# A change to a kernel

A Trainium2 kernel in raw Bass. Each change is traced through the code before it is run; then its result is given, and at the end why.

## The inputs

From the reference program:

~~~python
kernel_name = 'mk_seq_postln_d2_jaxref_r8_15b184'
~~~

The reference program's inputs, by name, type and shape:

~~~text
L0_attn_x: float32 [4, 1024, 128]
L0_attn_Wqkv: float32 [384, 128]
L0_attn_Wout: float32 [128, 128]
L0_ffn_Wg: float32 [8, 128]
L0_ffn_W1: float32 [8, 256, 128]
L0_ffn_W2: float32 [8, 256, 128]
L0_ffn_W3: float32 [8, 128, 256]
L1_attn_w_qkv: float32 [384, 128]
L1_attn_w_out: float32 [128, 128]
L1_attn_b_out: float32 [128]
L1_ffn_rW1: float32 [128, 256]
L1_ffn_rb1: float32 [256]
L1_ffn_rW2: float32 [256, 4]
L1_ffn_rb2: float32 [4]
L1_ffn_We1: float32 [4, 128, 512]
L1_ffn_be1: float32 [4, 512]
L1_ffn_We2: float32 [4, 512, 128]
L1_ffn_be2: float32 [4, 128]
~~~

## The kernel

This version passes the check below. Parts that the changes do not touch are left out, as marked.

~~~python
from contextlib import ExitStack
import numpy as np
import concourse.bass as bass
from concourse import mybir
ALU = mybir.AluOpType
ACT = mybir.ActivationFunctionType
AXX = mybir.AxisListType.X
F32 = mybir.dt.float32
F32R = mybir.dt.float32r
U32 = mybir.dt.uint32
P = 128
B, T, D, H = 4, 1024, 128, 16
DK = D // H
NTOK = B * T
CH = 512
TPC = CH // P
CPB = T // CH
KT = T // P
NT = NTOK // P
HG = 4
G = H // HG
NG = B * G
SLOT = 32
E0, F0 = 8, 256
E1, F1 = 4, 512
NH = E0 * F0 // P
# ... lines 27 to 30 left out
NS = 2
NP = 4
AHEAD = 2
CP = 6
PAIRS = KT * HG
# ... lines 36 to 42 stand in the diff
    HEADS = (0, 2, 1, 3)
    LEAD = 4
    SAVE_PREV, SAVE_0 = 1, 7
    def __init__(self, sem):
# ... lines 47 to 67 left out
        last = {(qc, kt): (kt == self.last_kt[qc], kt) for qc, kt in ends}
        self.blocks_at = [sorted((b for b in ends if ends[b] == n), key=lambda b: (b[0], last[b]))
                          for n in range(self.N)]
        self.V = len(ends)
# ... lines 72 to 90 left out
        self.pv_done = sem("l0_pv_done")
        self.o_saved = sem("l0_o_saved")
        self.o_kept = [sem(f"l0_o_kept{h}") for h in range(CPB)]
# ... lines 94 to 100 left out
    def read_by(self, n):
        k = n if n >= 0 else n + self.N
        return sum(len(b) for b in self.blocks_at[:k + 2]) - (0 if n >= 0 else self.V)
    def values_before(self, i):
        return self.V * i
class Full:
# ... lines 107 to 113 stand in the diff
        self.S = len(self.steps)
        assert self.S % NP == 0 and self.S * PAIRS_STEP == PAIRS
        self.last = [s for s, x in enumerate(self.steps) if x[4]]
        self.E = HG * self.S
        self.gap = HG * (self.last[0] + 1)
# ... lines 119 to 132 left out
        self.pv_done = sem("l1_pv_done")
        self.o_saved = sem("l1_o_saved")
        self.o_kept = [sem(f"l1_o_kept{h}") for h in range(CPB)]
# ... lines 136 to 154 left out
        self.eng, self.sem, self.base, self.n = eng, sem, 0, 0
    def at(self, base):
        self.base, self.n = base, 0
    def link(self, ins, apart=None):
# ... lines 159 to 163 left out
def build_program(nc, d, out):
    with ExitStack() as ctx:
        def sb(name, shape, dt=F32):
            return ctx.enter_context(nc.sbuf_tensor(name, shape, dt))
        def sem(name):
            return ctx.enter_context(nc.semaphore(name))
        with ExitStack() as overlay:
            bank = [overlay.enter_context(nc.psum_tensor(f"bank{i}", [P, CH], F32)) for i in range(4)]
            pair = [overlay.enter_context(nc.psum_tensor(f"hid_pair{i}", [P, 2, CH], F32)) for i in range(2)]
            hbank = [pair[0][:, 0, :], pair[0][:, 1, :], pair[1][:, 0, :], pair[1][:, 1, :]]
        with ExitStack() as overlay:
            causal_o = [overlay.enter_context(nc.psum_tensor(f"causal_o{h}", [P, CH], F32)) for h in range(CPB)]
            triple = [overlay.enter_context(nc.psum_tensor(f"triple{i}", [P, 3, CH], F32)) for i in range(2)]
        with ExitStack() as overlay:
            sbank = [overlay.enter_context(nc.psum_tensor(f"score{i}", [P, CH], F32)) for i in range(SB)]
            full_o = overlay.enter_context(nc.psum_tensor("full_o", [P, CH], F32))
            ring = [overlay.enter_context(nc.psum_tensor(f"max_pair{i}", [P, 2, CH], F32)) for i in range(2)]
        ident = sb("ident", [P, P])
        bound = sb("bound", [P, 2, P])
        iota8 = sb("iota8", [P, E0])
        w_qkv0 = sb("w_qkv0", [P, 3, P])
        w_qkv1 = sb("w_qkv1", [P, 5, P])
# ... lines 186 to 192 stand in the diff
        rb2 = sb("rb2", [P, E1])
        be1 = sb("be1", [P, NH])
        be2 = sb("be2", [P, E1])
        x_tm = sb("x_tm", [P, NT, D])
        v_all = sb("v_all", [P, NT, D])
        o_sb = [sb(f"o_sb{h}", [P, CH]) for h in range(CPB)]
# ... lines 199 to 202 left out
        xt = [sb(f"xt{i}", [P, CH]) for i in range(2)]
# ... lines 204 to 206 left out
        qk_hi = [sb(f"qk_hi{i}", [P, CH]) for i in range(4)]
        qk_lo = [sb(f"qk_lo{i}", [P, CH]) for i in range(4)]
        with ExitStack() as overlay:
            rh = overlay.enter_context(nc.sbuf_tensor("rh", [P, 2, CH], F32))
            hid_lo = [overlay.enter_context(nc.sbuf_tensor(f"hid_lo{i}", [P, CH], F32R)) for i in range(HB)]
            y_tmp = overlay.enter_context(nc.sbuf_tensor("y_tmp", [P, CH], F32))
# ... lines 213 to 216 left out
        rot = [sb(f"rot{i}", [P, CH]) for i in range(4)]
        st6 = sb("st6", [P, 2, TPC, 6])
        mv = sb("mv", [P, 2, TPC, 2])
        rstd = sb("rstd", [P, 2, TPC])
        mhalf = sb("mhalf", [P, TPC])
        euler = sb("euler", [P, TPC * E1])
# ... lines 223 to 226 left out
        lead = sb("lead", [P, TPC])
        e_sm = sb("e_sm", [P, TPC, E1])
        p12 = sb("p12", [P, 2, TPC])
# ... lines 230 to 235 left out
        w_hi = [sb(f"w_hi{k}", [P, NH * P], F32R) for k in range(2)]
        w_lo = [sb(f"w_lo{k}", [P, NH * P], F32R) for k in range(2)]
        with ExitStack() as overlay:
            def osb(name, shape, dt=F32):
                return overlay.enter_context(nc.sbuf_tensor(name, shape, dt))
# ... lines 241 to 248 left out
            with ExitStack() as layer_only:
                probs = [layer_only.enter_context(nc.sbuf_tensor(f"probs{k}", [P, HG, CH], F32)) for k in range(NP)]
        with ExitStack() as overlay:
            x_hi = [osb(f"x_hi{i}", [P, CH], F32R) for i in range(2)]
            x_lo = [osb(f"x_lo{i}", [P, CH], F32R) for i in range(2)]
            ot = osb("ot", [P, CH])
            res = [osb("res0", [P, TPC, D])]
# ... lines 256 to 271 stand in the diff
        k_scr1 = nc.dram_tensor("k_scr1", [B, H, HALVES, T], F32, kind="Internal").ap()
        o_scr = [nc.dram_tensor(f"o_scr{n}", [B, G, P, T], F32, kind="Internal").ap() for n in range(2)]
        rcp_scr = [nc.dram_tensor(f"rcp_scr{n}", [2, P, SUMS], F32, kind="Internal").ap() for n in range(2)]
        gate_scr = nc.dram_tensor("gate_scr", [2, E0, CH], F32, kind="Internal").ap()
# ... lines 276 to 283 left out
        apart = sem("apart")
# ... lines 285 to 288 left out
        layers = [Causal(sem), Full(sem)]
        X_GROUPS = [(0,), (1,), (2, 3), (4, 5, 6, 7)]
        x_group = [k for k, cs in enumerate(X_GROUPS) for c in cs]
        class Stage:
            def __init__(self, n):
# ... lines 294 to 323 left out
                self.x_lower = sem(f"st{n}_x_lower")
                self.s_done = sem(f"st{n}_s_done")
                self.hid_ready = sem(f"st{n}_hid_ready")
                self.y_done = sem(f"st{n}_y_done")
                self.y_saved = sem(f"st{n}_y_saved")
                self.y_turned = sem(f"st{n}_y_turned")
                self.stats = sem(f"st{n}_stats")
                self.rstd = sem(f"st{n}_rstd")
                self.stats2 = sem(f"st{n}_stats2")
                self.rstd2 = sem(f"st{n}_rstd2")
                self.norm2 = sem(f"st{n}_norm2")
# ... lines 335 to 342 stand in the diff
                    self.qk_ready = sem("st1_qk_ready")
                    self.v_ready = sem("st1_v_ready")
                    self.xt2_turned = sem("st1_xt2_turned")
                    self.xt2_ready = sem("st1_xt2_ready")
# ... lines 347 to 354 stand in the diff
        CONSTS = [(bound, "bound"), (iota8, "iota8"), (w_o[0], "w_o0"), (w_o[1], "w_o1")]
        WEIGHTS = [(w_qkv1, "w_qkv1"), (wg, "wg"), (w3, "w3"), (rw1, "rw1"), (rb1, "rb1"), (rw2, "rw2"),
                   (be1, "be1"), (be2, "be2")]
# ... lines 358 to 365 left out
        def pe_slot_scores(pe, L, i, p, n):
# ... lines 367 to 370 left out
            for bk, j, kt, q0, w, off in L.order_of(n):
                r, rows = slot_rows(j)
                last = nc.tensor.matmul(triple[n % 2][:, bk, off:off + w], k_st[p][rows, kt * P:(kt + 1) * P],
# ... lines 374 to 489 left out
        def sp_load_causal(sp, L, i, p, heads=range(HG)):
# ... lines 491 to 795 left out
        def pe_qkv(st, w, x, par):
            for a in range(2):
                nc.tensor.matmul(hbank[2 * par + a], w[:, a, :], x[:, :], start=True, stop=True)
            for t in range(TPC):
                last = nc.tensor.matmul(bank[par][:, t * P:(t + 1) * P], x[:, t * P:(t + 1) * P], w[:, 2, :],
# ... lines 801 to 816 left out
        def sp_store_pair(sp, st, c, b, hh):
            sp.wait_ge(st.halves_lo, 2 * (c + 1))
            sp.wait_ge(st.halves_hi, 2 * (c + 1))
# ... lines 820 to 824 left out
        PAIR = 4 * 16
# ... lines 826 to 832 stand in the diff
        SPC = NH
        GATES_AT, WEIGH_AT = 1, 3
        EARLY = (3, 6, 8, 11)
# ... lines 836 to 843 stand in the diff
        def slice_of(n):
            return slice(n * P, (n + 1) * P)
        def pe_hidden(pe, st, c, par, n, layer):
            pe.wait_ge(st.s_done, c * SPC + n + 1)
# ... lines 848 to 854 stand in the diff
                                            stop=(a == 2))
            last.then_inc(st.h_ready, 1)
        def front_banks(layer, front):
            if layer == 1 and front == 0:
# ... lines 859 to 872 stand in the diff
                if n == pl.x2_turn:
                    pe.wait_ge(st.norm2, back + 1)
                    if front is not None:
                        pe.wait_ge(st.gate_pre, front + 1)
                    pe_turn_tiles(bank[2], x_out).then_inc(st.xt2_turned, 1)
                for k, at in enumerate((pl.q, pl.k)):
                    if n == at:
                        pe.wait_ge(st.xt2_ready, back + 1)
                        if k == 1:
                            pe.wait_ge(st.rot_done, 2 * back + 1)
                        for a in range(2):
                            last = nc.tensor.matmul(bank[2 + a][:, :], w_qkv1[:, 2 * k + a, :], xt2[:, :],
                                                    start=True, stop=True)
                        last.then_inc(st.qk_ready, 1)
                if n == pl.v:
                    pe.wait_ge(st.rot_done, 2 * back + 2)
                    for t in range(TPC):
                        last = nc.tensor.matmul(bank[2][:, slice_of(t)], xt2[:, slice_of(t)], w_qkv1[:, 4, :],
                                                start=True, stop=True)
                    last.then_inc(st.v_ready, 1)
            if front is not None:
                lo, hi = front_banks(layer, front)
                if n == pl.o_proj:
# ... lines 896 to 898 left out
                    for t in range(TPC):
                        last = nc.tensor.matmul(lo[:, slice_of(t)], ot[:, slice_of(t)], w_o[layer][:, :],
# ... lines 901 to 905 left out
                if n == pl.hidden:
                    pe.wait_ge(st.xt_ready, front + 1)
                    pe.wait_ge(st.x_upper, front + 1)
                    if back is not None:
                        pe.wait_ge(st.stats2, back + 1)
                    for f in range(2):
                        last = nc.tensor.matmul((lo, hi)[f], rw1[:, slice_of(f)], xt[0][:, :], start=True,
                                                stop=True)
                    last.then_inc(st.router_h, 1)
# ... lines 915 to 920 stand in the diff
                    else:
                        pe.wait_ge(st.rh_ready, front + 1)
                        for t in range(TPC):
                            for f in range(2):
# ... lines 925 to 950 stand in the diff
            for n in range(SPC):
                pe_beside(pe, st, n, back, front, 1 - par, layer)
                if layer == 1 and n == GATES_AT:
                    pe_turn_gates(pe, st, c)
                lead = n + h_lead[layer]
                if lead < SPC:
# ... lines 957 to 972 stand in the diff
                pe.wait_ge(L.ring_free, PAIRS * NG)
            for n in EARLY_STEPS.get(s, ()):
                pe_beside(pe, st, n, None, 0, 0, 1)
        def pe_end(pe, st, layer):
            if layer == 0:
                for n in range(SPC):
                    pe_beside(pe, st, n, None, 0, 0, layer)
            else:
                pe.wait_ge(st.gate_pre, 1)
# ... lines 982 to 987 left out
            for n in range(SPC):
                pe_beside(pe, st, n, 2 * B - 1, None, 0, layer)
                if layer == 0:
                    pe_pair_beside_back(pe, layers[1], n)
# ... lines 992 to 997 stand in the diff
                if layer == 0 and n in (pl.k, pl.v):
                    a = 0 if n == pl.k else 1
                    act.wait_ge(st.rot_sum, 2 * back + a + 1)
# ... lines 1001 to 1006 stand in the diff
                    nc.scalar.activation(xt[0][:, :], turn_bank(layer, front), ACT.Copy).then_inc(st.xt_ready, 1)
                    nc.scalar.activation(x_hi[par][:, :], turn_bank(layer, front), ACT.Copy).then_inc(st.x_upper, 1)
                if n == pl.hidden:
                    act.wait_ge(st.router_h, front + 1)
# ... lines 1011 to 1020 stand in the diff
            wait_used(act, st.gates_kept, 16 * f)
# ... lines 1022 to 1034 stand in the diff
                                         bias=be1[:, n:n + 1]).then_inc(st.s_done, 1)
                    if n == GATES_AT + 2:
                        act_save_gates(act, st, c)
                m = n - LATE[layer]
                if m >= 0:
# ... lines 1040 to 1048 stand in the diff
                if n == plan[layer].o_turn:
# ... lines 1050 to 1060 stand in the diff
                act_beside(act, st, n, 2 * B - 1, None, 0, layer)
        def dve_stats(c_, x, k, signal):
            for t in range(TPC):
                ins = nc.vector.bn_stats(st6[:, k, t, :], x[:, t, :])
            c_.link(ins, apart)
# ... lines 1066 to 1116 left out
        def dve_beside(dve, st, n, back, front, par, layer):
            pl = plan[layer]
            fc, bc = dve_front[0], dve_back[0]
            if back is not None:
                if n == pl.y_turn:
                    bc.at(back * BACK_LINKS)
                    dve.wait_ge(st.y_turned, back + 1)
                    bc.link(nc.vector.tensor_tensor(res[1][:, :, :], xs[back % 3][:, :, :],
                                                    bank[3][:, :].rearrange("p (t c) -> p t c", c=D), ALU.add))
                    dve_stats(bc, res[1], 1, st.stats2)
                    assert bc.n == BACK_LINKS
                if n == pl.norm2:
                    dve.wait_ge(st.rstd2, back + 1)
                    if layer == 1:
# ... lines 1131 to 1160 stand in the diff
                    dve_rcp(dve, st, front + 1)
                if n == pl.o_proj:
                    fc.at(front * FRONT_LINKS[layer] + layer)
                    dve.wait_ge(st.o_proj, front + 1)
                    dve.sem_inc(apart, 1)
                    fc.link(nc.vector.tensor_tensor(res[0][:, :, :], x_tm[:, bass.ds(front * TPC, TPC), :],
# ... lines 1167 to 1172 left out
                if n == pl.norm:
                    dve.wait_ge(st.rstd, front + 1)
                    dve_normalise(res[0], xs[front % 3], 0).then_inc(st.norm, 1)
                if n == pl.x_turn:
                    if layer == 1 and front == 0:
# ... lines 1178 to 1183 stand in the diff
                if n == pl.router:
                    dve_top2(dve, fc, st, front, layer)
                if n == pl.weigh:
                    dve_weights(dve, fc, st, front, layer)
                if n == pl.weigh + layer:
                    dve_spread(fc, st)
                    assert fc.n == FRONT_LINKS[layer], fc.n
# ... lines 1191 to 1232 stand in the diff
                dve_front[0].link(nc.vector.memset(sc8[:, :, E1:8], -1.0))
            for n in range(SPC):
                dve_beside(dve, st, n, None, 0, 0, layer)
                if layer == 1 and n == plan[1].x_turn:
                    for k in range(2):
                        dve.wait_ge(raw_loaded[k], 32)
                        nc.vector.tensor_copy(w_hi[k][:, :], w_raw[k][:, :]).then_inc(w_upper, 1)
                if n == (plan[0].norm, plan[1].x_turn)[layer]:
                    for k in range(2):
                        dve.wait_ge(w_upper, 2 * layer + k + 1)
                        nc.vector.tensor_tensor(w_lo[k][:, :], w_raw[k][:, :], w_hi[k][:, :].bitcast(F32),
# ... lines 1244 to 1249 stand in the diff
            for u in range(B - 1):
                dve_chunk(dve, st, 2 * u + 1, 1, 2 * u, 2 * u + 2, layer)
# ... lines 1252 to 1260 stand in the diff
                    dve_pair_beside_back(dve, layers[1], n)
        def pool_rstd(pool, pc, wait, sig, k, val):
            pool.wait_ge(wait, val)
# ... lines 1264 to 1276 stand in the diff
                                    ALU.pow).then_inc(st.gate_exp, 1)
        def pool_divide(pool, st, f):
# ... lines 1279 to 1300 stand in the diff
            pool_rstd(pool, pc, st.stats, st.rstd, 0, 1)
            pool_gate_exp(pool, st, 0)
            for c in range(2 * B + 1):
                front = c + 1 < 2 * B
# ... lines 1305 to 1320 stand in the diff
                tiles = slice(c * TPC, (c + 1) * TPC)
                sp.dma_start(x_tm[:, tiles, :], x_tiles[:, tiles, :]).then_inc(st.x_in[x_group[c]], 16)
            st = stages[0]
# ... lines 1324 to 1336 left out
            sp_causal(sp, layers[0])
            st = stages[1]
            def keep_gates(st, c):
                sp.wait_ge(st.gate_t, c + 1)
                sp.dma_start(gate_scr[c % 2, :, :], gate_rows[:, :]).then_inc(st.gates_kept, 16)
# ... lines 1342 to 1351 stand in the diff
                sp_store_halves(sp, st, c, c // 2, c % 2)
                sp.wait_ge(st.stored, STORES * (c + 1))
                sp.wait_ge(st.v_saved, c + 1)
                sp.wait_ge(st.x_kept, c + 1)
                sp.sem_inc(st.done, 1)
# ... lines 1357 to 1408 left out
        def _(act):
            st = stages[0]
            for c in range(2 * B + 1):
# ... lines 1412 to 1414 left out
                if c > 0:
                    par = (c - 1) % 2
                    act.wait_ge(st.qkv_ready, c)
                    for a in range(2):
                        nc.scalar.activation(half_of(c - 1, a, 0)[:, :].bitcast(F32R), hbank[2 * par + a],
                                             ACT.Copy).then_inc(st.halves_hi, 1)
# ... lines 1421 to 1424 left out
            act_end(act, stages[2], 1)
        @block.vector
        def _(dve):
            dve.sem_inc(layers[1].pv_done, NP)
            for layer, st in enumerate(stages[1:]):
# ... lines 1430 to 1436 stand in the diff
            for c in range(2 * B):
                par = c % 2
                dve.wait_ge(st.qkv_ready, c + 1)
                for a in range(2):
                    dve.wait_ge(st.halves_hi, 2 * c + a + 1)
                    nc.vector.tensor_tensor(half_of(c, a, 1)[:, :].bitcast(F32R), hbank[2 * par + a],
                                            half_of(c, a, 0)[:, :], ALU.subtract).then_inc(st.halves_lo, 1)
                nc.vector.tensor_copy(v_all[:, c * TPC:(c + 1) * TPC, :],
                                      bank[par][:, :].rearrange("p (t c) -> p t c", c=D)).then_inc(st.v_saved, 1)
# ... lines 1446 to 1521 left out
~~~

## The check

Each version is built for the chip and then run in the instruction-level simulator with its race detector on. The run must end, and the outputs must be finite and agree with the reference within bounds. A version can fail by a data race, a semaphore race, a deadlock, NaN or inf, wrong values, a read of memory that it has not written, or a refusal by the build. The simulator fills memory that was never written with NaN and refuses most reads of bytes that still belong to an earlier tile.

## Change 1, to the kernel above

~~~diff
--- before.py
+++ after.py
@@ -36,7 +36,7 @@
 PAIRS_STEP = 2
 SB = 3
 HB = 4
-LATE = (0, 2)
+LATE = (2, 2)
 HALVES = 3 * DK
 SUMS = H * CH // P
 class Causal:
@@ -107,7 +107,7 @@
     HEADS = (1, 3, 0, 2)
     TURN_0, TURN_1 = 10, 2
     FIRST = PAIRS - 2 * PAIRS_STEP
-    BESIDE_BACK = {6: (0, 1), 7: (2, 3), 8: (4, 5)}
+    BESIDE_BACK = {1: (0,), 2: (1,), 4: (2, 3), 7: (4,), 8: (5, 6), 9: (7,)}
     def __init__(self, sem):
         self.n = 1
         self.steps = [(qc, kt, qc * CH, CH, kt == KT - 1) for qc in range(CPB) for kt in range(KT)]
@@ -186,7 +186,9 @@
         w_o = [sb(f"w_o{n}", [P, D]) for n in range(2)]
         b_o1 = sb("b_o1", [P, D])
         wg = sb("wg", [P, E0])
-        w3 = sb("w3", [P, NH, P])
+        with ExitStack() as overlay:
+            w3 = overlay.enter_context(nc.sbuf_tensor("w3", [P, NH, P], F32))
+        w3_lo = sb("w3_lo", [P, NH, P], F32R)
         rw1 = sb("rw1", [P, F0])
         rb1 = sb("rb1", [P, 2])
         rw2 = sb("rw2", [P, 2, E1])
@@ -256,16 +258,15 @@
             xs = [osb("xs0", [P, TPC, D])]
             gate_rows = osb("gate_rows", [E0, CH])
             act_s = [osb(f"act_s{i}", [P, CH]) for i in range(2)]
-            with ExitStack() as layer_only:
-                hid_hi = [layer_only.enter_context(nc.sbuf_tensor(f"hid_hi{i}", [P, CH], F32R)) for i in range(HB)]
-            lin_u = [osb(f"lin_u{i}", [P, CH]) for i in range(2)]
-            hid = [osb(f"hid{i}", [P, CH]) for i in range(2)]
+            hid_hi = [osb(f"hid_hi{i}", [P, CH], F32R) for i in range(HB)]
             gate_all = [osb("gate_all0", [P, 2, CH])]
             y_sb = osb("y_sb", [P, CH])
             res.append(osb("res1", [P, TPC, D]))
             xs += [osb(f"xs{i}", [P, TPC, D]) for i in (1, 2)]
             x_out = osb("x_out", [P, TPC, D])
             gate_all += [osb(f"gate_all{k}", [P, 2, CH]) for k in range(1, E0 // 2)]
+            hid = [o_sb[1], osb("hid1", [P, CH])]
+            w3_hi = osb("w3_hi", [P, NH, P], F32R)
         q_scr0 = nc.dram_tensor("q_scr0", [B, P, 2, T], F32, kind="Internal").ap()
         k_scr0 = nc.dram_tensor("k_scr0", [B, H, 2, DK, T], F32, kind="Internal").ap()
         q_scr1 = nc.dram_tensor("q_scr1", [B, H, HALVES, T], F32, kind="Internal").ap()
@@ -335,8 +336,13 @@
                 self.chain = sem(f"st{n}_chain")
                 self.back_chain = sem(f"st{n}_back_chain")
                 self.pool_chain = sem(f"st{n}_pool_chain")
+                self.y_used = sem(f"st{n}_y_used")
+                self.y_sum = sem(f"st{n}_y_sum")
                 if n == 1:
-                    self.u_done = sem("st1_u_done")
+                    self.m_done = sem("st1_m_done")
+                    self.hi_done = sem("st1_hi_done")
+                    self.w3_upper = sem("st1_w3_upper")
+                    self.w3_lower = sem("st1_w3_lower")
                     self.x_kept = sem("st1_x_kept")
                     self.rot_done = sem("st1_rot_done")
                     self.rot_sum = sem("st1_rot_sum")
@@ -347,8 +353,6 @@
                 else:
                     self.rh_ready = sem("st2_rh_ready")
                     self.router_h = sem("st2_router_h")
-                    self.y_used = sem("st2_y_used")
-                    self.y_sum = sem("st2_y_sum")
         stages = [Stage(n) for n in range(3)]
         block = ctx.enter_context(nc.Block())
         FIRST = [(ident, "ident"), (w_qkv0, "w_qkv0")]
@@ -826,7 +830,7 @@
         class Beside:
             pass
         plan = [Beside(), Beside()]
-        for pl, steps in ((plan[0], (2, 4, 6, 7, 8, 9, 1, 1, 3, 4, None, 5, 7, 9)),
+        for pl, steps in ((plan[0], (2, 4, 6, 7, 8, 9, 1, 1, 3, 4, None, 6, 8, 10)),
                           (plan[1], (5, 7, None, None, None, None, 1, 1, 3, 6, 8, 11, 13, None))):
             (pl.y_turn, pl.norm2, pl.x2_turn, pl.q, pl.k, pl.v,
              pl.o_turn, pl.o_proj, pl.norm, pl.x_turn, pl.hidden, pl.router, pl.weigh, pl.g_turn) = steps
@@ -836,8 +840,10 @@
         EARLY_STEPS = {s: [n] for s, n in zip(EARLY, (plan[1].o_proj, plan[1].x_turn, plan[1].hidden, plan[1].router))}
         RH_AT = 8
         n_exp = [E0, E1]
-        h_banks, h_lead = [2, 4], [1, 3]
+        h_banks, h_lead = [2, 4], [3, 3]
         y_bank = [bank[0][:, :], bank[1][:, :]]
+        lower = [[qk_hi[2], qk_hi[3], qk_lo[2], qk_lo[3]], hid_lo]
+        y_part = [o_sb[0], y_tmp]
         def wait_used(eng, signal, count):
             if not isinstance(count, int) or count > 0:
                 eng.wait_ge(signal, count)
@@ -848,7 +854,7 @@
             if n == 0:
                 pe.wait_ge(st.x_lower, c + 1)
             if layer == 0:
-                pe.wait_ge(st.u_done, c * SPC + n + 1)
+                pe.wait_ge(st.m_done, c * SPC + n + 1)
             for k in range(2 if layer == 0 else 1):
                 for a, (w, x) in enumerate(((w_hi[k], x_hi[par]), (w_lo[k], x_hi[par]), (w_hi[k], x_lo[par]))):
                     last = nc.tensor.matmul(hbank[2 * k + n % h_banks[layer]], w[:, slice_of(n)], x[:, :], start=(a == 0),
@@ -859,14 +865,13 @@
                 return hbank[0], hbank[1]
             return bank[2][:, :], bank[3][:, :]
         def turn_bank(layer, front):
-            return front_banks(layer, front)[1 - layer]
+            return front_banks(layer, front)[0]
         def pe_beside(pe, st, n, back, front, par, layer):
             pl = plan[layer]
             if back is not None:
                 if n == pl.y_turn:
                     pe.wait_ge(st.y_saved, back + 2)
-                    if layer == 1:
-                        pe.wait_ge(st.gate_t, min(back + 2, 2 * B))
+                    pe.wait_ge(st.gate_t, min(back + 2, 2 * B))
                     for t in range(TPC):
                         last = nc.tensor.transpose(bank[3][:, slice_of(t)], y_sb[:, slice_of(t)], ident[:, :])
                     last.then_inc(st.y_turned, 1)
@@ -915,6 +920,7 @@
                 if n == pl.router:
                     if layer == 0:
                         pe.wait_ge(st.xt_ready, front + 1)
+                        pe.wait_ge(st.x_upper, front + 1)
                         for t in range(TPC):
                             last = nc.tensor.matmul(lo[:, t * 8:t * 8 + 8], xt[0][:, slice_of(t)], wg[:, :],
                                                     start=True, stop=True)
@@ -925,26 +931,26 @@
                                 last = nc.tensor.matmul(lo[:, t * E1:(t + 1) * E1], rh[:, f, slice_of(t)],
                                                         rw2[:, f, :], start=(f == 0), stop=(f == 1))
                     last.then_inc(st.router_in, 1)
-                if n == pl.g_turn:
+                if n == pl.g_turn and front > 0:
                     pe_turn_gates(pe, st, front)
         def pe_turn_gates(pe, st, f):
             pe.wait_ge(st.gates, f + 1)
             for t in range(TPC):
                 last = nc.tensor.transpose(bank[3][0:E0, slice_of(t)], gts[:, 0, t, :], ident[:, :])
             last.then_inc(st.gates_turned, 1)
-        def pe_product(pe, st, c, n):
-            pe.wait_ge(st.hid_ready, c * SPC + n + 1)
-            nc.tensor.matmul(bank[0][:, :], w3[:, n, :], hid[n % 2][:, :], start=(n == 0),
-                             stop=(n == SPC - 1)).then_inc(st.y_done, 1)
-        def pe_split_product(pe, st, c, n):
-            per = SPC // E1
+        def pe_product(pe, st, c, n, layer):
+            per = SPC // n_exp[layer]
             e, f = n // per, n % per
             if f == 0:
-                wait_used(pe, st.y_used, c * E1 + e - 1)
+                wait_used(pe, st.y_used, c * n_exp[layer] + e - 1)
             pe.wait_ge(st.hid_ready, c * SPC + n + 1)
-            hi, lo = hid_hi[n % HB], hid_lo[n % HB]
-            for a, (w, x) in enumerate(((w_hi[1], hi), (w_lo[1], hi), (w_hi[1], lo))):
-                last = nc.tensor.matmul(y_bank[e % 2], w[:, slice_of(n)], x[:, :], start=(f == 0 and a == 0),
+            hi, lo = hid_hi[n % HB][:, :], lower[layer][n % HB][:, :].bitcast(F32R)
+            if layer == 0:
+                up, down = w3_hi[:, n, :], w3_lo[:, n, :]
+            else:
+                up, down = w_hi[1][:, slice_of(n)], w_lo[1][:, slice_of(n)]
+            for a, (w, x) in enumerate(((up, hi), (down, hi), (up, lo))):
+                last = nc.tensor.matmul(y_bank[e % 2], w, x, start=(f == 0 and a == 0),
                                         stop=(f == per - 1 and a == 2))
             last.then_inc(st.y_done, 1)
         def pe_chunk(pe, st, c, par, back, front, layer):
@@ -957,16 +963,15 @@
                     pe_hidden(pe, st, c, par, lead, layer)
                 elif front is not None:
                     pe_hidden(pe, st, front, 1 - par, lead - SPC, layer)
-                if layer == 0:
-                    if n == 0:
-                        pe.wait_ge(st.y_saved, c + 1)
-                    pe_product(pe, st, c, n)
-                else:
-                    pe_split_product(pe, st, c, n)
+                pe_product(pe, st, c, n, layer)
         def pe_first_hidden(pe, st, layer):
             pe.wait_ge(w_lower, 2 * (layer + 1))
             for n in range(h_lead[layer]):
+                if layer == 0 and n == 2:
+                    pe_turn_gates(pe, st, 0)
                 pe_hidden(pe, st, 0, 0, n, layer)
+            if layer == 0:
+                pe.wait_ge(st.w3_lower, 1)
         def pe_early_front(pe, L, s):
             st = stages[2]
             if s == EARLY[0]:
@@ -992,6 +997,10 @@
         def act_beside(act, st, n, back, front, par, layer):
             pl = plan[layer]
             if back is not None:
+                if layer == 0 and n == pl.norm2:
+                    act.wait_ge(st.norm2, back + 1)
+                    nc.scalar.activation(x_tm[:, bass.ds(back * TPC, TPC), :], x_out[:, :, :],
+                                         ACT.Copy).then_inc(st.x_kept, 1)
                 if n == pl.x2_turn:
                     act.wait_ge(st.xt2_turned, back + 1)
                     nc.scalar.activation(xt2[:, :], bank[2][:, :], ACT.Copy).then_inc(st.xt2_ready, 1)
@@ -1001,6 +1010,11 @@
                     act.wait_ge(st.done, back + 1)
                     nc.scalar.activation(qk_hi[a][:, :].bitcast(F32R), rot[2 * a][:, :],
                                          ACT.Copy).then_inc(st.halves_hi, 1)
+                if layer == 0 and n == pl.v:
+                    act.wait_ge(st.v_ready, back + 1)
+                    nc.scalar.activation(v_all[:, bass.ds(back * TPC, TPC), :],
+                                         bank[2][:, :].rearrange("p (t c) -> p t c", c=D),
+                                         ACT.Copy).then_inc(st.v_saved, 1)
             if front is not None:
                 if n == pl.x_turn and (layer == 0 or front > 0):
                     act.wait_ge(st.x_turned, front + 1)
@@ -1011,10 +1025,7 @@
                     for f in range(2):
                         last = nc.scalar.activation(rh[:, f, :], front_banks(layer, front)[f], ACT.Gelu, bias=rb1[:, f:f + 1])
                     last.then_inc(st.rh_ready, 1)
-                if layer == 0 and n == pl.router + 1:
-                    act.wait_ge(st.gate_pre, front + 1)
-                    nc.scalar.activation(p12[:, 1, :], lead[:, :], ACT.Exp).then_inc(st.gate_exp, 1)
-                if n == pl.g_turn:
+                if n == pl.g_turn and front > 0:
                     act_save_gates(act, st, front)
         def act_save_gates(act, st, f):
             act.wait_ge(st.gates_turned, f + 1)
@@ -1022,13 +1033,22 @@
             nc.scalar.activation(gate_rows[:, :], bank[3][0:E0, :], ACT.Copy).then_inc(st.gate_t, 1)
         def act_aside(act, st, c, n, back, front, par, layer):
             act_beside(act, st, n, back, front, par, layer)
+        def act_upper(act, st, m):
+            act.wait_ge(st.m_done, NS + m + 1)
+            wait_used(act, st.y_done, m - HB + 1)
+            nc.scalar.activation(hid_hi[m % HB][:, :], hid[m % 2][:, :], ACT.Copy).then_inc(st.hi_done, 1)
         def act_chunk(act, st, c, par, back, front, layer):
             for n in range(SPC):
                 act.wait_ge(st.h_ready, c * SPC + n + 1)
-                wait_used(act, st.hid_ready, c * SPC + n - 1)
                 if layer == 0:
+                    act.wait_ge(st.m_done, c * SPC + n + 1)
                     nc.scalar.activation(act_s[n % 2][:, :], hbank[n % 2], ACT.Silu).then_inc(st.s_done, 1)
+                    if c + n > 0:
+                        act_upper(act, st, c * SPC + n - 1)
+                    if c == 0 and n == 1:
+                        act_save_gates(act, st, 0)
                 else:
+                    wait_used(act, st.hid_ready, c * SPC + n - 1)
                     wait_used(act, st.y_done, c * SPC + n - HB + 1)
                     nc.scalar.activation(hid_hi[n % HB][:, :], hbank[n % h_banks[1]], ACT.Gelu, bias=be1[:, n:n + 1])
                     nc.scalar.activation(act_s[n % 2][:, :], hbank[n % h_banks[1]], ACT.Gelu,
@@ -1040,9 +1060,6 @@
                     act_aside(act, st, c, m, back, front, 1 - par, layer)
                 elif not isinstance(c, int) or c > 0:
                     act_aside(act, st, c - 1, m + SPC, None, c, par, layer)
-            if layer == 0:
-                act.wait_ge(st.y_done, (c + 1) * SPC)
-                nc.scalar.activation(y_sb[:, :], bank[0][:, :], ACT.Copy).then_inc(st.y_saved, 1)
         def act_end(act, st, layer):
             for n in range(SPC) if layer == 0 else ():
                 act_beside(act, st, n, None, 0, 0, layer)
@@ -1050,11 +1067,15 @@
                     for k in range(2):
                         act.wait_ge(raw_loaded[k], 16 * (layer + 1))
                         nc.scalar.activation(w_hi[k][:, :], w_raw[k][:, :], ACT.Copy).then_inc(w_upper, 1)
+                    act.wait_ge(layers[0].pv_done, layers[0].V * NG)
+                    nc.scalar.activation(w3_hi[:, :, :], w3[:, :, :], ACT.Copy).then_inc(st.w3_upper, 1)
             act_chunk(act, st, 0, 0, None, 1, layer)
             for u in range(B - 1):
                 act_chunk(act, st, 2 * u + 1, 1, 2 * u, 2 * u + 2, layer)
                 act_chunk(act, st, 2 * u + 2, 0, 2 * u + 1, 2 * u + 3, layer)
             act_chunk(act, st, 2 * B - 1, 1, 2 * B - 2, None, layer)
+            if layer == 0:
+                act_upper(act, st, 2 * B * SPC - 1)
             for n in range(SPC - LATE[layer], SPC):
                 act_aside(act, st, 2 * B - 1, n, None, None, 0, layer)
             for n in range(SPC):
@@ -1131,30 +1152,17 @@
                         dve.wait_ge(st.done, back + 1)
                     dve.sem_inc(apart, 1)
                     dve_normalise(res[1], x_out, 1).then_inc(st.norm2, 1)
-                    if layer == 0:
-                        dve.wait_ge(st.norm2, back + 1)
-                        dve.sem_inc(apart, 1)
-                        nc.vector.tensor_copy(x_tm[:, bass.ds(back * TPC, TPC), :],
-                                              x_out[:, :, :]).then_inc(st.x_kept, 1)
                 for a, at in enumerate((pl.q, pl.k)):
                     if n == at:
                         dve.wait_ge(st.qk_ready, 2 * back + a + 1)
+                        wait_used(dve, st.halves_lo, 2 * back)
                         half = slice(par * CH, (par + 1) * CH)
                         nc.vector.tensor_tensor(rot[2 * a][:, :], bank[2][:, :], rope_a[:, half], ALU.mult)
                         nc.vector.tensor_tensor(rot[2 * a + 1][:, :], bank[3][:, :], rope_b[:, half],
                                                 ALU.mult).then_inc(st.rot_done, 1)
-                if n == pl.v:
-                    dve.wait_ge(st.v_ready, back + 1)
-                    dve.sem_inc(apart, 1)
-                    nc.vector.tensor_copy(v_all[:, bass.ds(back * TPC, TPC), :],
-                                          bank[2][:, :].rearrange("p (t c) -> p t c", c=D)).then_inc(st.v_saved, 1)
-                    for a in range(2):
-                        dve.wait_ge(st.halves_hi, 2 * back + a + 1)
-                        nc.vector.tensor_tensor(qk_lo[a][:, :].bitcast(F32R), rot[2 * a][:, :], qk_hi[a][:, :],
-                                                ALU.subtract).then_inc(st.halves_lo, 1)
             if front is not None:
                 if n == pl.o_turn - 1:
-                    if layer == 0:
+                    if layer == 0 and front == 0:
                         dve.wait_ge(st.o_loaded, 2 * 16 * (front + 1))
                         nc.vector.tensor_tensor(ot[:, :], o_raw[:, :], o_rcp[:, :], ALU.mult).then_inc(st.ot_ready, 1)
                 if n == (pl.o_turn - 1 if front == 0 else 10):
@@ -1178,6 +1186,7 @@
                         dve.wait_ge(st.x_turned, 1)
                         nc.vector.tensor_copy(xt[0][:, :], turn_bank(1, 0)).then_inc(st.xt_ready, 1)
                         nc.vector.tensor_copy(x_hi[0][:, :], turn_bank(1, 0)).then_inc(st.x_upper, 1)
+                if n == pl.x_turn and (layer == 1 or front == 0):
                     dve.wait_ge(st.x_upper, front + 1)
                     nc.vector.tensor_tensor(x_lo[par][:, :], xt[0][:, :], x_hi[par][:, :].bitcast(F32),
                                             ALU.subtract).then_inc(st.x_lower, 1)
@@ -1191,42 +1200,52 @@
         BACK_LINKS = 2
         FRONT_LINKS = [11, 14]
         dve_front, dve_back = [None], [None]
-        def dve_weigh(dve, st, c, e):
+        def dve_weigh(dve, st, c, e, layer):
+            n_e = n_exp[layer]
             dve.wait_ge(st.gate_in[e // 2], 16 * (c + 1))
-            dve.wait_ge(st.y_done, c * SPC + (e + 1) * (SPC // E1))
+            dve.wait_ge(st.y_done, c * SPC + (e + 1) * (SPC // n_e))
             if e == 0:
                 wait_used(dve, st.y_turned, c)
             elif e > 1:
-                dve.wait_ge(st.y_sum, 2 * c + e - 1)
-            nc.vector.scalar_tensor_tensor((y_sb if e == 0 else y_tmp)[:, :], y_bank[e % 2], be2[:, e:e + 1],
-                                           gate_all[e // 2][:, e % 2, :], ALU.add, ALU.mult).then_inc(st.y_used, 1)
+                dve.wait_ge(st.y_sum, (n_e - 2) * c + e - 1)
+            to = (y_sb if e == 0 else y_part[layer])[:, :]
+            gate = gate_all[e // 2][:, e % 2, :]
+            if layer == 0:
+                nc.vector.tensor_tensor(to, y_bank[e % 2], gate, ALU.mult).then_inc(st.y_used, 1)
+            else:
+                nc.vector.scalar_tensor_tensor(to, y_bank[e % 2], be2[:, e:e + 1], gate, ALU.add,
+                                               ALU.mult).then_inc(st.y_used, 1)
+        def dve_lower0(dve, st, m):
+            dve.wait_ge(st.hi_done, m + 1)
+            wait_used(dve, st.y_done, m - HB + 1)
+            nc.vector.tensor_tensor(lower[0][m % HB][:, :].bitcast(F32R), hid[m % 2][:, :],
+                                    hid_hi[m % HB][:, :].bitcast(F32), ALU.subtract).then_inc(st.hid_ready, 1)
         def dve_chunk(dve, st, c, par, back, front, layer):
             per = SPC // n_exp[layer]
             for n in range(SPC):
                 e = n // per
                 if layer == 0:
-                    if e % 2 == 0 and n % per == 0:
-                        dve.wait_ge(st.gate_in[e // 2], 16 * (c + 1))
-                    wait_used(dve, st.y_done, c * SPC + n - 1)
-                    dve.wait_ge(st.h_ready, c * SPC + n + 1)
-                    nc.vector.tensor_tensor(lin_u[n % 2][:, :], hbank[2 + n % 2], gate_all[e // 2][:, e % 2, :],
-                                            ALU.mult).then_inc(st.u_done, 1)
-                    dve.wait_ge(st.u_done, NS + c * SPC + n + 1)
-                    dve.wait_ge(st.s_done, h_banks[layer] + c * SPC + n + 1)
-                    nc.vector.tensor_tensor(hid[n % 2][:, :], act_s[n % 2][:, :], lin_u[n % 2][:, :],
-                                            ALU.mult).then_inc(st.hid_ready, 1)
+                    m = c * SPC + n
+                    dve.wait_ge(st.s_done, h_banks[0] + m + 1)
+                    wait_used(dve, st.hid_ready, m - 1)
+                    nc.vector.tensor_tensor(hid[n % 2][:, :], hbank[2 + n % 2], act_s[n % 2][:, :],
+                                            ALU.mult).then_inc(st.m_done, 1)
+                    if m > 0:
+                        dve_lower0(dve, st, m - 1)
                 else:
                     wait_used(dve, st.y_done, c * SPC + n - HB + 1)
                     dve.wait_ge(st.s_done, h_banks[layer] + c * SPC + n + 1)
                     nc.vector.tensor_tensor(hid_lo[n % HB][:, :], act_s[n % 2][:, :], hid_hi[n % HB][:, :].bitcast(F32),
                                             ALU.subtract).then_inc(st.hid_ready, 1)
                     if n % per == WEIGH_AT and (n > per or back is not None):
-                        dve_weigh(dve, st, c if n > per else back, (e - 1) % E1)
+                        dve_weigh(dve, st, c if n > per else back, (e - 1) % E1, 1)
                 m = n - LATE[layer]
                 if m >= 0:
                     dve_beside(dve, st, m, back, front, 1 - par, layer)
                 elif not isinstance(c, int) or c > 0:
                     dve_beside(dve, st, m + SPC, None, c, par, layer)
+                if layer == 0 and n % 2 == 0 and (n > 2 or back is not None):
+                    dve_weigh(dve, st, c if n > 2 else back, (n // 2 - 2) % E0, 0)
         def dve_end(dve, st, layer):
             dve_front[0], dve_back[0] = Chain(dve, st.chain), Chain(dve, st.back_chain)
             if layer == 1:
@@ -1244,6 +1263,8 @@
                                                 ALU.subtract).then_inc(w_lower, 1)
             if layer == 0:
                 dve.wait_ge(rope_loaded, 16 * 2)
+                for h in range(2):
+                    dve.wait_ge(layers[0].o_kept[h], 16 * NG)
             else:
                 dve.wait_ge(layers[1].o_saved, CPB * NG)
             dve_chunk(dve, st, 0, 0, None, 1, layer)
@@ -1252,9 +1273,11 @@
                 dve_chunk(dve, st, 2 * u + 2, 0, 2 * u + 1, 2 * u + 3, layer)
             dve_chunk(dve, st, 2 * B - 1, 1, 2 * B - 2, None, layer)
             if layer == 1:
-                dve_weigh(dve, st, 2 * B - 1, E1 - 1)
+                dve_weigh(dve, st, 2 * B - 1, E1 - 1, 1)
             if layer == 0:
-                dve.wait_ge(st.hid_ready, 2 * B * SPC)
+                dve_lower0(dve, st, 2 * B * SPC - 1)
+                for e in (E0 - 2, E0 - 1):
+                    dve_weigh(dve, st, 2 * B - 1, e, 0)
             for n in range(SPC):
                 dve_beside(dve, st, n, 2 * B - 1, None, 1, layer)
                 if layer == 0:
@@ -1264,13 +1287,21 @@
             pool.sem_inc(apart_pool, 1)
             pc.link(nc.gpsimd.tensor_scalar(rstd[:, k, :], mv[:, k, :, 1], EPS, None, ALU.add))
             nc.gpsimd.tensor_tensor(rstd[:, k, :], rstd[:, k, :], mhalf[:, :], ALU.pow).then_inc(sig, 1)
-        def pool_back(pool, pc, st, c, layer):
-            pool_rstd(pool, pc, st.stats2, st.rstd2, 1, c + 1)
-            if layer == 0:
-                for a in range(2):
-                    pool.wait_ge(st.rot_done, 2 * c + a + 1)
-                    nc.gpsimd.tensor_tensor(rot[2 * a][:, :], rot[2 * a][:, :], rot[2 * a + 1][:, :],
-                                            ALU.add).then_inc(st.rot_sum, 1)
+        def pool_rot(pool, st, c, a):
+            pool.wait_ge(st.rot_done, 2 * c + a + 1)
+            nc.gpsimd.tensor_tensor(rot[2 * a][:, :], rot[2 * a][:, :], rot[2 * a + 1][:, :],
+                                    ALU.add).then_inc(st.rot_sum, 1)
+        def pool_qk_lower(pool, st, c, a):
+            pool.wait_ge(st.halves_hi, 2 * c + a + 1)
+            nc.gpsimd.tensor_tensor(qk_lo[a][:, :].bitcast(F32R), rot[2 * a][:, :], qk_hi[a][:, :],
+                                    ALU.subtract).then_inc(st.halves_lo, 1)
+        def pool_x_lower(pool, st, f):
+            pool.wait_ge(st.x_upper, f + 1)
+            nc.gpsimd.tensor_tensor(x_lo[f % 2][:, :], xt[0][:, :], x_hi[f % 2][:, :].bitcast(F32),
+                                    ALU.subtract).then_inc(st.x_lower, 1)
+        def pool_gate_exp0(pool, st, f):
+            pool.wait_ge(st.gate_pre, f + 1)
+            nc.gpsimd.tensor_tensor(p12[:, 1, :], euler[:, 0:TPC], lead[:, :], ALU.pow).then_inc(st.gate_exp, 1)
         def pool_gate_exp(pool, st, f):
             pool.wait_ge(st.gate_pre, f + 1)
             nc.gpsimd.tensor_tensor(e_sm[:, :, :], euler[:, :].rearrange("p (t e) -> p t e", e=E1), sc8[:, :, 0:E1],
@@ -1279,22 +1310,52 @@
             pool.wait_ge(st.o_loaded, 2 * 16 * (f + 1))
             wait_used(pool, st.o_proj, f)
             nc.gpsimd.tensor_tensor(ot[:, :], o_raw[:, :], o_rcp[:, :], ALU.mult).then_inc(st.ot_ready, 1)
-        def pool_add(pool, st, c, e):
-            pool.wait_ge(st.y_used, c * E1 + e + 1)
+        def pool_add(pool, st, c, e, layer):
+            n_e = n_exp[layer]
+            pool.wait_ge(st.y_used, c * n_e + e + 1)
             if e > 1:
-                pool.wait_ge(st.y_sum, 2 * c + e - 1)
-            nc.gpsimd.tensor_tensor(y_sb[:, :], y_sb[:, :], y_tmp[:, :],
-                                    ALU.add).then_inc(st.y_sum if e < E1 - 1 else st.y_saved, 1)
+                pool.wait_ge(st.y_sum, (n_e - 2) * c + e - 1)
+            nc.gpsimd.tensor_tensor(y_sb[:, :], y_sb[:, :], y_part[layer][:, :],
+                                    ALU.add).then_inc(st.y_sum if e < n_e - 1 else st.y_saved, 1)
         def pool_experts0(pool, st):
             pc = Chain(pool, st.pool_chain)
-            for f in range(2):
-                pool_rstd(pool, pc, st.stats, st.rstd, 0, f + 1)
-            for c in range(2 * B):
-                if c + 2 < 2 * B:
-                    pool_rstd(pool, pc, st.stats, st.rstd, 0, c + 3)
-                if c == 2 * B - 1:
+            pool_rstd(pool, pc, st.stats, st.rstd, 0, 1)
+            pool.wait_ge(st.w3_upper, 1)
+            nc.gpsimd.tensor_tensor(w3_lo[:, :, :], w3[:, :, :], w3_hi[:, :, :].bitcast(F32),
+                                    ALU.subtract).then_inc(st.w3_lower, 1)
+            pool_gate_exp0(pool, st, 0)
+            for c in range(2 * B + 1):
+                front = c + 1 < 2 * B
+                if front:
+                    pool_divide(pool, st, c + 1)
+                if c > 0:
+                    pool_add(pool, st, c - 1, E0 - 2, 0)
+                    pool_add(pool, st, c - 1, E0 - 1, 0)
+                if front:
+                    pool_rstd(pool, pc, st.stats, st.rstd, 0, c + 2)
+                if c == 2 * B:
                     pool_fill_values(pool, layers[1])
-                pool_back(pool, pc, st, c, 0)
+                if c > 0:
+                    pool_rstd(pool, pc, st.stats2, st.rstd2, 1, c)
+                if front:
+                    pool_x_lower(pool, st, c + 1)
+                if c < 2 * B:
+                    pool_add(pool, st, c, 1, 0)
+                if front:
+                    pool_gate_exp0(pool, st, c + 1)
+                if c < 2 * B:
+                    pool_add(pool, st, c, 2, 0)
+                if c > 0:
+                    for a in range(2):
+                        pool_rot(pool, st, c - 1, a)
+                if c < 2 * B:
+                    pool_add(pool, st, c, 3, 0)
+                if c > 0:
+                    for a in range(2):
+                        pool_qk_lower(pool, st, c - 1, a)
+                if c < 2 * B:
+                    pool_add(pool, st, c, 4, 0)
+                    pool_add(pool, st, c, 5, 0)
         def pool_experts1(pool, st):
             pc = Chain(pool, st.pool_chain)
             pool_divide(pool, st, 0)
@@ -1305,16 +1366,16 @@
                 if front:
                     pool_divide(pool, st, c + 1)
                 if c > 0:
-                    pool_add(pool, st, c - 1, E1 - 1)
+                    pool_add(pool, st, c - 1, E1 - 1, 1)
                 if front:
                     pool_rstd(pool, pc, st.stats, st.rstd, 0, c + 2)
                 if c > 0:
-                    pool_back(pool, pc, st, c - 1, 1)
+                    pool_rstd(pool, pc, st.stats2, st.rstd2, 1, c)
                 if c < 2 * B:
-                    pool_add(pool, st, c, 1)
+                    pool_add(pool, st, c, 1, 1)
                     if front:
                         pool_gate_exp(pool, st, c + 1)
-                    pool_add(pool, st, c, 2)
+                    pool_add(pool, st, c, 2, 1)
         @block.sync
         def _(sp):
             def load_x(c):
@@ -1342,10 +1403,8 @@
                 sp.wait_ge(st.gates_kept, 16 * (c + 1))
             def load_gates(st, c, pairs):
                 for k in pairs:
-                    if c > 0 and st is stages[1]:
-                        sp.wait_ge(st.u_done, NS + (c - 1) * SPC + (k + 1) * (SPC // (E0 // 2)))
-                    elif c > 0:
-                        sp.wait_ge(st.y_used, (c - 1) * E1 + 2 * (k + 1))
+                    if c > 0:
+                        sp.wait_ge(st.y_used, (c - 1) * (E0 if st is stages[1] else E1) + 2 * (k + 1))
                     rows = gate_scr[c % 2, 2 * k:2 * k + 2, :]
                     sp.dma_start(gate_all[k][:, :, :], rows[None, :, :].broadcast_to([P, 2, CH])).then_inc(st.gate_in[k], 16)
             def store_chunk(c):
@@ -1430,7 +1489,7 @@
                 dve.sem_inc(st.s_done, h_banks[layer])
                 dve.sem_inc(st.y_saved, 1)
                 dve.sem_inc(st.done, 1)
-            dve.sem_inc(stages[1].u_done, NS)
+            dve.sem_inc(stages[1].m_done, NS)
             dve.sem_inc(stages[0].v_saved, 2)
             dve_fill_values(dve, layers[0])
             st = stages[0]
~~~

### Trace

1. Diff order.
 - `LATE` for layer 0 goes 0 to 2, and `BESIDE_BACK` is respread.
 - `w3` moves to an overlay. `w3_lo` and `w3_hi` are new F32R, `hid_hi` becomes lasting, `lin_u` goes, and `hid[0]` aliases `o_sb[1]`.
 - `y_used` and `y_sum` exist for both stages. `m_done` replaces `u_done`; `hi_done`, `w3_upper` and `w3_lower` are new.
 - `plan[0]`: router 5 to 6, weigh 7 to 8, g_turn 9 to 10.
 - `h_lead[0]` goes 1 to 3; `lower` and `y_part` are new.
 - `turn_bank` becomes the low bank (bank 2) in both layers.
 - `pe_product` is unified with split operands. Front 0's gate turn moves to `pe_first_hidden`.
 - ACT gains `x_kept`, `v_saved` and `act_upper`, and loses the layer-0 `Exp` and `y_saved`.
 - DVE gains `dve_lower0` and layer-0 `dve_weigh`. Pool gains the qk and x lower halves, `pow` and the adds.
 - `load_gates` waits on `y_used`.

2. Hidden ring, layer 0. `m_done` starts at NS = 2 and `s_done` at `h_banks[0]` = 2. PE for item 2 waits `s_done >= 3` and `m_done >= 3`, so ACT and DVE have both finished item 0, which used hbank[0] and hbank[2]. ACT for item 2 waits `m_done >= 3`, so `act_s[0]` is free. DVE for item 2 waits `hid_ready >= 1`, so item 0's lower half has read `hid[0]`; `dve_lower0` itself waited `hi_done >= 1`, so ACT's read is done too. The ring closes.

3. Upper and lower rings of 4. For m = 4, `act_upper` and `dve_lower0` both wait `y_done >= 1`, and PE's y_done for item 0 follows all three products. Slot 0 is free. After the last chunk, item 127 gets `act_upper(st, 127)` and `dve_lower0(dve, st, 127)`; `hid_ready` reaches 128, as PE's last product needs.

4. Start: could `pe_first_hidden` stall? Items 0 and 1 pass their `s_done` and `m_done` waits on the preset counts. Then `pe_turn_gates(pe, st, 0)` waits `gates >= 1`, which needs Pool's `pool_gate_exp0(pool, st, 0)`, which follows `w3_upper`, an ACT signal from `act_end` before `act_chunk`. ACT then runs n = 0 and n = 1 (both `h_ready` already sent) and saves the gates at n = 1. None of these waits on PE's item 2, so no cycle is visible.

5. Weigh counts, layer 0, n_e = 8, per = 2. At n = 4 expert 0 is weighed, at n = 14 expert 5, and at the next chunk's n = 0 and 2 experts 6 and 7. PE for expert 2 (n = 4) waits `y_used >= 1`, given by expert 0 in DVE's n = 4 trip. DVE's product at n = 4 needs hidden item 4, which PE issues at n = 1 (lead 3), so this advances. `y_sum` gets 6 per chunk (experts 1 to 6) and `y_saved` gets expert 7's, matching `(n_e - 2) * c + e - 1`.

6. Bank 3, layer 0, chunk c = 1 (back 0, front 2). At n = 2, y_turn waits `y_saved >= 2` and `gate_t >= min(2, 8)`. Front 1's gates are turned at n = 10 of chunk 0 and copied by ACT, so `gate_t` is 2. `y_saved` 2 comes from Pool after expert 7 of chunk 0, weighed at DVE's n = 2 of chunk 1. That trip needs `s_done` for item 18, whose hidden matmul PE issued at the lead position in chunk 0 (n = 15, lead 18). It closes.

7. Bank 2, layer 0, with the new plan: the tuple gives x2_turn = 6, q = 7, k = 8, v = 9, and now router = 6. Does the order in `pe_beside` still hold at n = 6? The back part stands first. Its unchanged lines are `if n == pl.x2_turn:`, `pe.wait_ge(st.norm2, back + 1)`, `if front is not None: pe.wait_ge(st.gate_pre, front + 1)`. The front part comes later in the same call and holds `if n == pl.router:`, whose matmuls end in `last.then_inc(st.router_in, 1)`.

8. Numbers. In chunk 0 back is None, so the x2 wait is skipped and front 1's router runs at n = 6. With front 0 from `pe_end`, `gate_pre` becomes 2. In chunk 1, back = 0 and front = 2: at n = 6 PE waits `gate_pre >= 3`. The third increment belongs to front 2: Pool's `pool_gate_exp0` waits `gate_pre, f + 1` before reading `lead`, so it is sent once per front after the top-two work. That work is `dve_top2`, called under `if n == pl.router`.

9. Could `gate_pre` rise without the router? The body of `dve_top2` is left out. Its input, the router logits of front 2, can only come from the matmuls into `lo` in step 7, which sit behind the blocked wait in PE's own stream. The presets in the vector block add to `s_done`, `y_saved`, `done`, `m_done`, `pv_done` and `v_saved`, none to `gate_pre`. With the old plan the router stood at n = 5, ahead of the n = 6 wait. Here PE waits for DVE, and DVE waits for a matmul behind that wait. The Trainium skill gives each engine its own instruction stream synchronised through semaphores, so nothing else supplies it.

10. Other engines at that point: PE has sent hidden items up to 16 + 5 + 3 = 24, so ACT and DVE run on to their m = 6 step (n = 8). DVE then blocks for the missing router result, and Pool on `gate_pre`. No other producer releases PE.

11. Remaining new accesses. `x_kept`: ACT waits `norm2` before reading `x_out`. `v_saved`: ACT waits `v_ready`. `pool_x_lower` waits `x_upper`; Pool's operands there are all SBUF, so no PSUM rule is touched. `o_sb` as `y_part[0]` and `hid[0]` is guarded by `o_kept >= 16 * NG` before DVE's first chunk. Overlay addresses for `w3`, `w3_hi` and the rest lie partly in left-out lines; no sum can be formed.

12. Forecast: the cycle in steps 7 to 9 stands on every schedule, at chunk 1, n = 6 of layer 0. The overlay placement is only an unproven risk. The expected first failure is that PE waits for ever on `gate_pre`.

Verdict before the run: it deadlocks (chance of passing: 5 in 100).

### Result

The version deadlocked.

~~~text
DeadlockException: Deadlock detected!
simulate(): machine quiescent with 16 timeline(s) still parked — deadlock:
  Core 0: DVE waits for PE, PE waits for DVE.
  The program has branches, so an instruction said to be still to come may never run.
  Core 0: DVE is stuck at I-5244 (TensorCopy, kernel.py:1098): st1_router_in (Sem176) is 2 and must be >= 3. PE I-9237 (Matmult, kernel.py:925) would add 1, but comes 8 instructions after I-9228, where PE is stuck; 5 more instructions would add to it.
  Core 0: PE is stuck at I-9228 (Matmult, kernel.py:798): st1_gate_pre (Sem177) is 2 and must be >= 3. DVE I-5260 (TensorTensor, kernel.py:1101) would add 1, but comes 12 instructions after I-5244, where DVE is stuck; 5 mo
~~~

## Trying a fix

Steps 7 to 9 found this fault. The message puts PE at I-9228, `st1_gate_pre` 2 of 3, and DVE at I-5244, `st1_router_in` 2 of 3. PE's own increment comes 8 instructions behind its wait, because `plan[0]` now gives `router` the 6 of `x2_turn`.

~~~diff
--- before.py
+++ after.py
@@ -831,5 +831,5 @@
             pass
         plan = [Beside(), Beside()]
-        for pl, steps in ((plan[0], (2, 4, 6, 7, 8, 9, 1, 1, 3, 4, None, 6, 8, 10)),
+        for pl, steps in ((plan[0], (2, 4, 6, 7, 8, 9, 1, 1, 3, 4, None, 5, 8, 10)),
                           (plan[1], (5, 7, None, None, None, None, 1, 1, 3, 6, 8, 11, 13, None))):
             (pl.y_turn, pl.norm2, pl.x2_turn, pl.q, pl.k, pl.v,
~~~

At n = 5 PE sends the router's matmuls, and DVE reaches `dve_top2` at its n = 7, whose hidden item PE issued at n = 4. `gate_pre` can then reach 3 before PE's x2 turn needs it. The router still waits for both ACT copies out of bank 2. The weights stay at 8, behind Pool's `pow`. Left-out SP waits, the new overlays and a race not reached in this run remain the main risks. Chance of passing: 66 in 100.

The patched version passed the check.

The passing run confirms that the router's logits at n = 5 break the cycle; none of the risks named in the forecast stopped that run, and the patched version was not run on a chip. The patch cures the fault and adds no wait. It gives up one part of the change, the router's move from 5 to 6. Moving `x2_turn`, `q`, `k` and `v` one step later is another place to mend, not tried. That the weights follow Pool's `pow` rests on left-out lines.

## Why change 1 failed

The deciding rule comes from the code: in one PE stream, a wait may not stand before the matmuls that its own signal depends on when no other producer exists. Before the change, the plan's numbers alone protected these lines, since the router had an earlier step than the x2 turn. The wait itself has to stay, because bank 2 holds the logits in `lo` and is the target of the x2 transpose. By the Trainium skill's overview page, engines run separate streams joined only by semaphores, so a chip would hang too (not run).

The trace in hindsight. The forecast before the run was right, by the real cause; steps 7 to 9 decided it. Step 10's item 24 recounts as 16 + 5 + 3, and DVE's stop in the router step agrees.

Step 1 is false at "the low bank (bank 2) in both layers": for layer 1, front 0, `front_banks` returns `hbank[0], hbank[1]`, so the low bank there is `hbank[0]`.

Step 9 rested partly on the left-out body of `dve_top2`; the message's TensorCopy waiting on `st1_router_in` settles that. The overlay doubt of step 11 is settled for the simulator only, since the patched version keeps the same buffers.

To carry over. When a schedule table moves a step onto another step's number, read the order of the branches inside the shared function: a wait in the earlier branch must not need a count that cannot be reached until the later branch of that same call has run. A count that earlier calls already supply is safe.
